# A change to a kernel

A Trainium2 kernel in raw Bass. Each change is traced through the code before it is run; then its result is given, and at the end why.

## The inputs

From the reference program:

~~~python
kernel_name = 'mk_xattn_ffn_d1_seqx_r2_6a9774'
~~~

The reference program's inputs, by name, type and shape:

~~~text
x: float32 [8, 512, 2048]
ctx_4096: float32 [8, 512, 2048]
L0_ffn_gate: float32 [8, 16]
L0_ffn_kernel: float32 [2048, 2048]
L0_ffn_bias: float32 [2048]
L0_ffn_lora_A: float32 [16, 32, 2048]
L0_ffn_lora_B: float32 [16, 2048, 32]
L0_ffn_lora_A_shared: float32 [32, 2048]
L0_ffn_lora_B_shared: float32 [2048, 32]
~~~

## The kernel

This version passes the check below. Parts that the changes do not touch are left out, as marked.

~~~python
from contextlib import ExitStack
import concourse.bass as bass
import numpy as np
from concourse import mybir
FP32 = mybir.dt.float32
FP16 = mybir.dt.float16
F32R = mybir.dt.float32r
U32 = mybir.dt.uint32
ALU = mybir.AluOpType
ACT = mybir.ActivationFunctionType
AXX = mybir.AxisListType.X
P = 128
B, L, D = 8, 512, 2048
TT = L // P
GC = 512
GPB = D // GC
NG = B * GPB
CT = GC // P
HALF = L // 2
TOPK = int(2 * np.log(L))
NT = B * TT
# ... lines 22 to 54 left out
def ahead(b, g, k):
    c = (g + k) // GPB
    return (b + c if c else b), (g + k) % GPB
def piece(b, g, h):
    return 2 * GPB * b + 2 * g + h - GPB * B
def later(b, i):
    return not (isinstance(b, int) and b == 0 and i == 0)
def build(nc, x, ctx, gate, w, bias, lora_ab, lora_as, lora_bsT, fwd_tab, inv_tab, eye, nyq_mask, fwd_pair, out):
    x2 = nc.dram_tensor("x2_scratch", [B, L, D + 1024], FP32).ap()[:, :, 0:D]
# ... lines 64 to 70 left out
    with ExitStack() as outer:
        def sb(name, shape, dt=FP32, where=outer):
            return where.enter_context(nc.sbuf_tensor(name, shape, dt))
        def sem(name, where=outer):
            return where.enter_context(nc.semaphore(name))
# ... lines 76 to 143 left out
        with ExitStack() as st:
# ... lines 145 to 161 left out
            eo = sb("eo", [P, CT, L], FP32, st)
            cr = sb("cr", [P, CT, L], FP32, st)
            wd = sb("wd", [P, CT, L], FP32, st)
            wt = sb("wt", [P, 2, CT, 4, P], FP16, st)
            m16 = sb("m16", [P, CT, 16], FP32, st)
            m12 = sb("m12", [P, CT, TOPK], FP32, st)
            nmax = sb("nmax", [P, CT], FP32, st)
            zsum = sb("zsum", [P, CT], FP32, st)
            rz = sb("rz", [P, CT], FP32, st)
            nyq = sb("nyq", [P, 1], FP32, st)
            wsum = sb("wsum", [P, KT], FP32, st)
            wtop = sb("wtop", [P, 4], FP32, st)
            rsum = sb("rsum", [P, TT], FP32, st)
            nm1 = sb("nm1", [P, TT], FP32, st)
            ssq = sb("ssq", [P, TT], FP32, st)
            eps1 = sb("eps1", [P, 1], FP32, st)
            ve1 = sb("ve1", [P, TT], FP32, st)
            bn1 = sb("bn1", [P, 2 * TT, TT * 6], FP32, st)
            mv1 = sb("mv1", [P, 2 * TT, 2], FP32, st)
            var_eps = sb("var_eps", [P, 2 * TT], FP32, st)
            negmean = sb("negmean", [P, 2 * TT], FP32, st)
            gsc = sb("gsc", [P, 1], FP32, st)
            wc = sb("wc", [P, D // 2], FP32, st)
            wch = sb("wch", [P, D // 2], FP16, st)
            ql = [xg[:, k, 2:4, :].rearrange("p t c -> p (t c)").bitcast(FP16).rearrange("p (t c) -> p t c", c=GC) for k in range(2)]
            w16 = [mi[:, 2 * k:2 * k + 2, :].rearrange("p a c -> p (a c)").bitcast(FP16).rearrange("p (j c) -> p j c", c=L) for k in range(2)]
            wcl = wc[:, :].bitcast(FP16)[:, 0:D // 2]
            ab_sum = ft[:, :, :, :].rearrange("p k s f -> p (k s f)")
            x_first = [mr[:, :, :].rearrange("p a c -> p (a c)"), mi[:, :, :].rearrange("p a c -> p (a c)"),
                       op[:, 0, :, :].rearrange("p a c -> p (a c)"), op[:, 1, :, :].rearrange("p a c -> p (a c)")]
            x_second = [a[:, :, :].rearrange("p a c -> p (a c)") for a in (wd, xv)] + [
                        spe[:, 1, :, :, :].rearrange("p a b c -> p (a b c)")[:, 0:D], spo[:, 1, :, :, :].rearrange("p a b c -> p (a b c)")]
            s_xs = [[sem(f"s_xs{i}{k}", st) for k in range(TT)] for i in range(2)]
            s_gate = sem("s_gate", st)
            gate_ok = sem("gate_ok", st)
            half_ok = sem("half_ok", st)
            var_ok = sem("var_ok", st)
            first_ok = sem("first_ok", st)
            top_spec = sem("top_spec", st)
            row_max = sem("row_max", st)
            top_read = sem("top_read", st)
            s_xr = sem("s_xr", st)
            s_xrow = sem("s_xrow", st)
            s_wc = sem("s_wc", st)
            tab_hi = sem("tab_hi", st)
            tab_lo = sem("tab_lo", st)
            q_norm = sem("q_norm", st)
            cols_ok = sem("cols_ok", st)
            u_sub = sem("u_sub", st)
            u_hi = sem("u_hi", st)
            u_lo = sem("u_lo", st)
            q_fold = sem("q_fold", st)
            q_hi = sem("q_hi", st)
            q_lo = sem("q_lo", st)
            q_spec = sem("q_spec", st)
            c_spec = sem("c_spec", st)
            a_spec = sem("a_spec", st)
            c_out = sem("c_out", st)
            v_out = sem("v_out", st)
            row_sum = sem("row_sum", st)
            row_mean = sem("row_mean", st)
            eps_ok = sem("eps_ok", st)
            cprod = sem("cprod", st)
            cp_sum = sem("cp_sum", st)
            cp_turn = sem("cp_turn", st)
            corr_spec = sem("corr_spec", st)
            corr_out = sem("corr_out", st)
            own = sem("own", st)
            max_ok = sem("max_ok", st)
            nmax_ok = sem("nmax_ok", st)
            top12_ok = sem("top12_ok", st)
            z_ok = sem("z_ok", st)
            rz_ok = sem("rz_ok", st)
# ... lines 235 to 241 stand in the diff
            oprod = sem("oprod", st)
            pair_sum = sem("pair_sum", st)
            op_sum = sem("op_sum", st)
            hi_sum = sem("hi_sum", st)
            out_spec = sem("out_spec", st)
            out_add = sem("out_add", st)
            row_used = sem("row_used", st)
            ve_ok = sem("ve_ok", st)
            rsn_ok = sem("rsn_ok", st)
            s_wx = sem("s_wx", st)
            wx_used = sem("wx_used", st)
            top_ok = sem("top_ok", st)
            topall_ok = sem("topall_ok", st)
            scale_ok = sem("scale_ok", st)
            wch_ok = sem("wch_ok", st)
            wcl_ok = sem("wcl_ok", st)
            with nc.Block() as block:
                @block.sync
                def _(sp):
                    def load_row(b, g):
                        if later(b, g):
                            sp.wait_ge(u_sub, 2 * (GPB * b + g))
                        load_v_row(sp, b, g)
                    def load_query(b, g):
                        sp.wait_ge(q_spec, 4 * (GPB * b + g) - 4)
                        load_x(sp, b, g)
                    def load_context(b, g):
                        sp.wait_ge(a_spec, 4 * (GPB * b + g) - 4)
                        load_ctx(sp, b, g)
                    def load_residual(b, g):
                        sp.dma_start(xv[:, :, :], x_g[b, :, :, g * GC:(g + 1) * GC]).then_inc(s_xr, 16)
                    def load_adapter(b, g):
                        n = GPB * b + g
                        if later(b, g):
                            sp.wait_ge(gate_ok, n)
                        sp.dma_start(wc[:, :], lora_ab[n]).then_inc(s_gate, 16)
                        sp.dma_start(gsc[:, :], gate[0, bass.ds(n, 1)].partition_broadcast(P)).then_inc(s_gate, 16)
                    def load_weights(b, g, h):
                        half_w, k = divmod(piece(b, g, h), KT)
                        sp.dma_start(wc[:, :], w_t[k, :, half_w * (D // 2):(half_w + 1) * (D // 2)]).then_inc(s_wc, 16)
                    def store_weights(b, g, h):
                        m = piece(b, g, h)
                        sp.wait_ge(wch_ok, m + 1)
                        sp.wait_ge(wcl_ok, m + 1)
                        half_w, k = divmod(m, KT)
                        half_cols = slice(half_w * (D // 2), (half_w + 1) * (D // 2))
                        sp.dma_start(w_pair[0, k, :, half_cols], wch[:, :]).then_inc(s_wst, 16)
                        sp.dma_start(w_pair[1, k, :, half_cols], wcl).then_inc(s_wst, 16)
                    def turn_weights(b, g):
                        n = GPB * b + g
# ... lines 292 to 301 stand in the diff
                        sp.wait_ge(row_used, NG - 2 * GPB)
                        sp.dma_start(xt[:, 0, :], x2_g[0, :, 0, :]).then_inc(s_xt[0], 16)
                        sp.dma_start(vl[:, :], ctx[0, L - 1, :].partition_broadcast(P)).then_inc(s_vl, 16)
                        sp.dma_start(xt[:, 1, :], x2_g[0, :, 1, :]).then_inc(s_xt[1], 16)
                    def first_chunk_of_w():
                        for part in range(2):
                            ks = slice(part * KT // 2, (part + 1) * KT // 2)
                            for a, dst in enumerate(("w_hi0", "w_lo0")):
                                sp.dma_start(early[dst][:, ks, :], w_pair[a, ks, :, 0:512].rearrange("k p o -> p k o")).then_inc(s_w[part], 16)
                    def step(b, g, more, lead, far, last, rows, convert):
                        n = GPB * b + g
                        if far:
                            load_row(*ahead(b, g, 3))
                            load_query(*ahead(b, g, 3))
                        if convert:
                            store_weights(b, g, 0)
                        if not convert:
                            sp.wait_ge(row_used, n + 1)
                            sp.dma_start(xrow[:, :], w_t[n]).then_inc(s_wx, 16)
                            load_adapter(b, g)
                        elif rows:
                            sp.wait_ge(row_used, n + 1)
                            nb, nt = ahead(b, g, 1)
                            sp.dma_start(xrow[:, :], x_g[nb + 2, :, nt, :]).then_inc(s_xrow, 16)
                        if convert:
                            sp.wait_ge(s_wst, 32 * piece(b, g, 0) + 32)
                            load_weights(b, g, 1)
                            if last and g == GPB - 2:
                                first_rows_of_x2()
                        if not last:
                            load_context(*ahead(b, g, 4))
                        if convert:
                            store_weights(b, g, 1)
                        if lead:
                            turn_weights(*ahead(b, g, 1))
                        if not convert:
                            sp.wait_ge(wx_used, n + 1)
                            nb, nt = ahead(b, g, 1)
                            sp.dma_start(xrow[:, :], x_g[nb + 2, :, nt, :]).then_inc(s_xrow, 16)
                        if convert:
                            if lead:
                                sp.wait_ge(s_wst, 32 * piece(b, g, 1) + 32)
                                load_weights(*ahead(b, g, 1), 0)
                                if last and g == GPB - 2:
                                    first_chunk_of_w()
                        sp.wait_ge(out_add, 4 * n + 4)
                        sp.dma_start(x2_g[b, :, :, g * GC:(g + 1) * GC], xv[:, :, :]).then_inc(s_st, 16)
                        if lead:
                            sp.wait_ge(s_st, 16 * n + 16)
                            load_residual(*ahead(b, g, 1))
                    sp.dma_start(ft[:, :, :, :], fwd_tab).then_inc(s_ft, 16)
                    sp.dma_start(nyq[:, :], nyq_mask).then_inc(s_ft, 16)
                    load_v_row(sp, 0, 0)
                    load_ctx(sp, 0, 0)
                    for t in range(TT):
                        sp.dma_start(x_first[t], x_g[0, :, t, :]).then_inc(s_xs[0][t], 16)
                    sp.dma_start(fp[:, :, :, :, :], fwd_pair).then_inc(s_tabs, 16)
                    load_row(0, 1)
                    load_ctx(sp, 0, 1)
                    sp.dma_start(it[:, :, :], inv_tab).then_inc(s_tabs, 16)
                    sp.dma_start(ident[:, :], eye).then_inc(s_tabs, 16)
                    for t in range(TT):
                        sp.dma_start(x_second[t], x_g[1, :, t, :]).then_inc(s_xs[1][t], 16)
                    sp.dma_start(xrow[:, :], x_g[2, :, 0, :]).then_inc(s_xrow, 16)
                    sp.wait_ge(a_spec, 4)
                    load_ctx(sp, 0, 2)
                    sp.wait_ge(q_spec, 4)
                    load_x(sp, 0, 2)
                    load_row(0, 2)
                    load_context(0, 3)
                    turn_weights(0, 0)
                    sp.wait_ge(var_ok, 2)
                    load_residual(0, 0)
                    for g in range(GPB):
                        step(0, g, True, True, True, False, True, False)
                    for b in range(1, B // 2):
# ... lines 378 to 381 left out
                    load_weights(B // 2, 0, 0)
                    for g in range(GPB):
                        step(B // 2, g, True, True, True, False, True, True)
                    for g in range(GPB):
                        step(B - 3, g, True, True, True, False, g < GPB - 1, True)
                    for g in range(GPB):
                        step(B - 2, g, True, True, True, False, False, True)
                    for g in range(GPB):
                        step(B - 1, g, g + 2 < GPB, g + 1 < GPB, g + 3 < GPB, True, False, True)
                @block.gpsimd
                def _(pool):
# ... lines 393 to 399 left out
                    def rest_of_u(b, g):
                        m, k = GPB * b + g, g % 2
                        for i, h in enumerate((1, 0)):
# ... lines 403 to 412 left out
                    def rest_of_q(b, g):
                        m, k = GPB * b + g, g % 2
                        pool.wait_ge(q_fold, 2 * m + 2)
                        for h, src in enumerate((qa[:, :, :], xg[:, k, 0:2, :])):
# ... lines 417 to 425 left out
                    def out_sums(b, g):
# ... lines 427 to 429 left out
                        for h, (re, im) in enumerate(((mr, mi), (wd, mr))):
# ... lines 431 to 467 left out
                    def step(b, g, more, lead, far, rows):
                        if more:
                            fold_q(*ahead(b, g, 2))
                        if lead:
                            corr_sums(*ahead(b, g, 1))
                        out_sums(b, g)
                        if far:
                            subtract_row(*ahead(b, g, 3))
                        if rows and g == GPB - 1:
                            next_rows(b)
                        if more:
                            rest_of_q(*ahead(b, g, 2))
                        if far:
                            rest_of_u(*ahead(b, g, 3))
# ... lines 482 to 497 left out
                    with pool.Fori(1, B // 2) as b:
                        for g in range(GPB):
                            step(b, g, True, True, True, True)
                    with pool.Fori(B // 2, B - 2) as b:
                        for g in range(GPB):
                            step(b, g, True, True, True, True)
                    for g in range(GPB):
                        step(B - 2, g, True, True, True, False)
                    for g in range(GPB):
                        if g == GPB - 1:
                            first_of_x2()
                        step(B - 1, g, g + 2 < GPB, g + 1 < GPB, g + 3 < GPB, False)
                @block.scalar
                def _(act):
# ... lines 512 to 525 left out
                            act.wait_ge(s_x[k], 16 * (2 * b + g // 2))
                        for t in range(TT):
                            if first:
                                act.wait_ge(s_xs[0][t], 16)
                            src = x_first[t][:, g * GC:(g + 1) * GC] if first else xg[:, k, t, :]
                            nc.scalar.activation(xg[:, k, t, :], src, ACT.Identity,
                                                 bias=nbb[:, t:t + 1], scale=rsb[:, t:t + 1]).then_inc(q_norm, 1)
                    def high_of_q(b, g):
                        m, k = GPB * b + g, g % 2
                        if later(b, g):
                            act.wait_ge(q_spec, 4 * m)
                        for h, src in enumerate((qa[:, :, :], xg[:, k, 0:2, :])):
                            act.wait_ge(q_fold, 2 * m + h + 1)
                            nc.scalar.activation(qh[:, 2 * h:2 * h + 2, :], src, ACT.Copy).then_inc(q_hi, 1)
                    def high_of_u(b, g, parts=(0, 1)):
                        m, k = GPB * b + g, g % 2
                        if later(b, g):
                            act.wait_ge(a_spec, 4 * m)
                        for i, h in enumerate((1, 0)):
                            if i not in parts:
                                continue
                            act.wait_ge(u_sub, 2 * m + i + 1)
                            nc.scalar.activation(uh[:, 2 * h:2 * h + 2, :], cg[:, k, 2 * h:2 * h + 2, :], ACT.Copy).then_inc(u_hi, 1)
                    def turn_row(b, g):
                        m = GPB * b + g
                        act.wait_ge(cp_sum, 2 * m + 2)
                        nc.scalar.activation(cp[0:1, EI, :], cp[0:1, EI, :], ACT.Copy, scale=-1.0).then_inc(cp_turn, 1)
                    def store_spectrum(b, g, which):
                        m, k = GPB * b + g, g % 2
                        spec, kept = ((a_spec, v_out), (c_spec, c_out))[which]
                        even, odd = TURN[0], TURN[2]
                        if later(b, g) and later(b, g - 1):
                            act.wait_ge(oprod, 8 * m - 12)
                        act.wait_ge(spec, 4 * m + 1)
                        nc.scalar.activation(spe[:, k, which, 0::2, :], ps[:, even, :].unsqueeze(1).broadcast_to([P, 2, GC]),
                                             ACT.Copy).then_inc(kept, 1)
                        act.wait_ge(spec, 4 * m + 2)
                        nc.scalar.activation(spe[:, k, which, 1, :], ps[:, even + 1, :], ACT.Copy, scale=nyq[:, 0:1]).then_inc(kept, 1)
                        act.wait_ge(kept, 4 * m + 1)
                        nc.scalar.activation(spe[0:1, k, which, 2, :], ps[0:1, even + 1, :], ACT.Copy).then_inc(kept, 1)
                        if later(b, g) and later(b, g - 1):
                            act.wait_ge(oprod, 8 * m - 8)
                        act.wait_ge(spec, 4 * m + 4)
                        nc.scalar.activation(spo[:, k, which, :, :], ps[:, odd:odd + 2, :], ACT.Copy, scale=(-1.0, 1.0)[which]).then_inc(kept, 1)
                    def corr_to_sbuf(b, g):
                        m = GPB * b + g
                        if later(b, g):
                            act.wait_ge(w_ready, 4 * m)
                        for j in range(CT):
                            act.wait_ge(corr_spec, 4 * m + j + 1)
                            nc.scalar.activation(eo[:, j, :], ps[:, TURN[j], :], ACT.Copy).then_inc(corr_out, 1)
                    def exponentials(b, g):
                        m = GPB * b + g
                        act.wait_ge(max_ok, m + 1)
                        nc.scalar.activation(nmax[:, :], m16[:, :, 0], ACT.Copy, scale=-1.0 / (QSCALE * TSCALE)).then_inc(nmax_ok, 1)
                        act.wait_ge(nmax_ok, m + 1)
                        for j in range(CT):
                            nc.scalar.activation(ps[:, j, :], cr[:, j, :], ACT.Exp, bias=nmax[:, j:j + 1],
                                                 scale=1.0 / (QSCALE * TSCALE)).then_inc(exp_ok, 1)
                    def sums_of_top(b, g):
                        m = GPB * b + g
                        act.wait_ge(top12_ok, m + 1)
                        for j in range(CT):
                            nc.scalar.activation(m12[:, j, :], m16[:, j, 0:TOPK], ACT.Exp, bias=nmax[:, j:j + 1],
                                                 scale=1.0 / (QSCALE * TSCALE), accum_out=zsum[:, j:j + 1]).then_inc(z_ok, 1)
                    def divide_w(b, g):
                        m = GPB * b + g
                        act.wait_ge(rz_ok, m + 1)
                        for j in range(CT):
                            act.wait_ge(exp_ok, 4 * m + j + 1)
                            nc.scalar.activation(ps[:, j, :], ps[:, j, :], ACT.Copy, scale=rz[:, j:j + 1]).then_inc(w_scaled, 1)
                    def high_of_w(b, g):
                        n = GPB * b + g
                        for j in range(CT):
                            act.wait_ge(w_ready, 4 * n + j + 1)
                            nc.scalar.activation(w16[0][:, j, :], ps[:, j, :], ACT.Copy, scale=WSCALE).then_inc(wt_hi, 1)
                    def weights_high(b, g, h):
                        m = piece(b, g, h)
                        if not (isinstance(m, int) and m == 0):
                            act.wait_ge(s_wst, 32 * m)
                        else:
                            act.wait_ge(scale_ok, 1)
                        act.wait_ge(s_wc, 16 * m + 16)
                        nc.scalar.activation(wch[:, :], wc[:, :], ACT.Copy, scale=w_scale[:, 0:1]).then_inc(wch_ok, 1)
                    def sum_of_weights(b, g):
                        n = GPB * b + g
                        act.wait_ge(s_wx, 16 * n + 16)
                        nc.scalar.activation(xrow[:, :], xrow[:, :], ACT.Abs, accum_out=wsum[:, bass.ds(n, 1)]).then_inc(wx_used, 1)
                    def row_statistics(b, g):
                        n = GPB * b + g
                        if g == 0 and later(b, g):
                            act.wait_ge(rsn_ok, 2 * b)
                        act.wait_ge(s_xrow, 16 * n + 16)
                        nc.scalar.activation(xrow[:, :], xrow[:, :], ACT.Copy, accum_out=rsum[:, g:g + 1]).then_inc(row_sum, 1)
                        act.wait_ge(row_sum, n + 1)
                        nc.scalar.activation(nm1[:, g:g + 1], rsum[:, g:g + 1], ACT.Copy, scale=-1.0 / D).then_inc(row_mean, 1)
                        act.wait_ge(row_mean, n + 1)
                        nc.scalar.activation(xrow[:, :], xrow[:, :], ACT.Square, bias=nm1[:, g:g + 1], accum_out=ssq[:, g:g + 1]).then_inc(row_used, 1)
                        if g == GPB - 1:
                            act.wait_ge(row_used, n + 1)
                            nc.scalar.activation(ve1[:, :], ssq[:, :], ACT.Identity, bias=eps1[:, 0:1], scale=QSCALE ** -2 / D).then_inc(ve_ok, 1)
                    def step(b, g, more, lead, far, rows, convert, first=False):
                        if convert and not first:
                            weights_high(b, g, 0)
                        if more:
                            high_of_q(*ahead(b, g, 2))
                        if rows and not first:
                            row_statistics(b, g)
                        if lead:
                            turn_row(*ahead(b, g, 1))
                        if first:
                            weights_high(b, g, 0)
                            row_statistics(b, g)
                        if far:
                            normalise(*ahead(b, g, 3))
                        if lead:
                            corr_to_sbuf(*ahead(b, g, 1))
                        if more:
                            store_spectrum(*ahead(b, g, 2), 1)
                            store_spectrum(*ahead(b, g, 2), 0)
                        if convert:
                            weights_high(b, g, 1)
                        if lead:
                            exponentials(*ahead(b, g, 1))
                        if far:
                            high_of_u(*ahead(b, g, 3), (0,))
                        if lead:
                            sums_of_top(*ahead(b, g, 1))
                            divide_w(*ahead(b, g, 1))
                            high_of_w(*ahead(b, g, 1))
                        if far:
                            high_of_u(*ahead(b, g, 3), (1,))
                        if not convert:
                            sum_of_weights(b, g)
                    act.wait_ge(s_ft, 32)
                    nc.scalar.activation(fth[:, :, :, :], ft[:, :, :, :], ACT.Copy).then_inc(tab_hi, 1)
                    nc.scalar.activation(fnh[:, :, :, :], ft[:, :, OR:OI + 1, :], ACT.Copy, scale=-1.0).then_inc(tab_hi, 1)
                    act.wait_ge(tab_lo, 1)
                    nc.scalar.activation(fnl[:, :, :, :], ftl[:, :, OR:OI + 1, :], ACT.Copy, scale=-1.0).then_inc(tab_hi, 1)
                    high_of_u(0, 0)
                    store_spectrum(0, 0, 1)
                    normalise(0, 0)
                    high_of_q(0, 0)
                    store_spectrum(0, 0, 0)
                    normalise(0, 1)
                    high_of_u(0, 1)
                    turn_row(0, 0)
                    high_of_q(0, 1)
                    corr_to_sbuf(0, 0)
                    act.wait_ge(var_ok, 2)
                    store_spectrum(0, 1, 1)
                    store_spectrum(0, 1, 0)
                    exponentials(0, 0)
                    sums_of_top(0, 0)
                    divide_w(0, 0)
                    high_of_w(0, 0)
                    high_of_u(0, 2)
                    normalise(0, 2)
                    act.wait_ge(eps_ok, 2)
                    for g in range(GPB):
                        step(0, g, True, True, True, True, False)
                    with act.Fori(1, B // 2) as b:
                        for g in range(GPB):
                            step(b, g, True, True, True, True, False)
                    for g in range(GPB):
                        step(B // 2, g, True, True, True, True, True, g == 0)
                    for g in range(GPB):
                        step(B - 3, g, True, True, True, True, True)
                    for g in range(GPB):
                        step(B - 2, g, True, True, True, False, True)
                    for g in range(GPB):
                        step(B - 1, g, g + 2 < GPB, g + 1 < GPB, g + 3 < GPB, False, True)
                    act.wait_ge(vl_ok, 1)
                    act.wait_ge(nb_ok, 1)
                    nc.scalar.activation(h[:, :], xt[:, 0, :], ACT.Identity, bias=nb2[:, 0:1], scale=rs2[:, 0:1]).then_inc(h_ok, 1)
                    act.wait_ge(h_ok, 1)
                    act.wait_ge(corr_spec, 4 * NG)
                    for q in range(2):
                        if q:
                            act.wait_ge(s_hh, 16)
                        nc.scalar.activation(h16[:, :], h[:, q * D // 2:(q + 1) * D // 2], ACT.Copy).then_inc(hi_ok, 1)
                        act.wait_ge(hi_ok, q + 1)
                        act.dma_start_transpose(early["h_hi0"][:, q * KT // 2:(q + 1) * KT // 2, :], h16[:, :]).then_inc(s_hh, 16)
                        act.wait_ge(lo_ok, q + 1)
                        act.dma_start_transpose(early["h_lo0"][:, q * KT // 2:(q + 1) * KT // 2, :], h_rest[q]).then_inc(s_hl[q], 16)
                @block.tensor
                def _(pe):
                    def forward_u(kind, k, part, fresh):
                        for r in range(2):
                            row = 2 * part + r
                            if fresh or kind < OR:
                                high, rest = fth[:, r, kind, :], ftl[:, r, kind, :]
                            else:
                                high, rest = fnh[:, r, kind - OR, :], fnl[:, r, kind - OR, :]
                            for i, (tab, val) in enumerate(((high, uh[:, row, :]), (rest, uh[:, row, :]), (high, cgl[:, k, row, :]))):
                                last = nc.tensor.matmul(ps[:, TURN[kind], :], tab, val, start=(fresh and r == 0 and i == 0),
                                                        stop=(r == 1 and i == 2), skip_group_check=not fresh)
                        return last
                    def forward_pair(bank, kind, pair, part):
                        for k in range(2):
                            for i, (tab, val) in enumerate(((0, 0), (1, 0), (0, 1))):
                                last = nc.tensor.matmul(ps[:, bank, :], fp[:, tab, k, kind, :], pair[val][:, 2 * part + k, :],
                                                        start=(k == 0 and i == 0), stop=(k == 1 and i == 2))
                        return last
                    def c_spectrum(b, g):
                        m, k = GPB * b + g, g % 2
                        pe.wait_ge(u_lo, 2 * m + 1)
                        for i in range(4):
                            if later(b, g):
                                pe.wait_ge(corr_out, 4 * m - 3 + i)
                            forward_u(i, k, 1, True).then_inc(c_spec, 1)
                    def v_spectrum(b, g):
                        m, k = GPB * b + g, g % 2
                        pe.wait_ge(u_lo, 2 * m + 2)
                        for i in range(4):
                            pe.wait_ge(c_out, 4 * m + (1, 3, 4, 4)[i])
                            forward_u(i, k, 0, False).then_inc(a_spec, 1)
                    def q_spectrum(b, g):
                        m, k = GPB * b + g, g % 2
                        pe.wait_ge(q_lo, 2 * m + 2)
                        if later(b, g) and not later(b, g - 1):
                            pe.wait_ge(cprod, 4)
                        for i in range(4):
                            if later(b, g) and later(b, g - 1):
                                pe.wait_ge(out_add, 4 * m - 7 + i)
                            forward_pair(4 + i, i, (qh, ql[k]), i // 2).then_inc(q_spec, 1)
                    def forward_w(bank, kind, part):
                        dst = ps[:, bank, :].rearrange("p (j c) -> p j c", c=P)
                        for k in range(2):
                            for i, (tab, val) in enumerate(((0, 0), (1, 0), (0, 1))):
                                last = nc.tensor.matmul(dst, fp[:, tab, k, kind, :], wt[:, val, :, 2 * part + k, :],
                                                        start=(k == 0 and i == 0), stop=(k == 1 and i == 2))
                        return last
                    def top_to_row():
                        pe.wait_ge(top_ok, 1)
                        nc.tensor.transpose(ps[0:1, 3, 0:P], wtop[:, 0:1], ident[:, :]).then_inc(top_spec, 1)
                    def top_to_all():
                        pe.wait_ge(row_max, 1)
                        nc.tensor.matmul(ps[:, 3, P:P + 1], ones[0:1, :], wtop[0:1, 1:2], start=True, stop=True).then_inc(topall_ok, 1)
                    def weight_spectra(b, g, lead, scale):
# ... lines 766 to 773 stand in the diff
                            if scale and i == 1:
                                top_to_all()
                            if scale and i == 3:
                                pe.wait_ge(top_read, 1)
                            forward_w(i, (ER, EI)[i % 2], i // 2).then_inc(w_spec, 1)
                        if lead:
                            pe.wait_ge(cprod, 4 * n + 8)
                        else:
                            pe.wait_ge(out_add, 4 * n)
                        for i in range(4):
                            forward_w(4 + i, (OR, OI)[i % 2], i // 2).then_inc(w_spec, 1)
                    def correlation(b, g):
                        m = GPB * b + g
                        pe.wait_ge(cp_turn, m + 1)
                        if not later(b, g):
                            pe.wait_ge(v_out, 4)
                        for j in range(CT):
                            if later(b, g):
                                pe.wait_ge(oprod, 8 * m - (6 if j < 2 else 4))
                            for h in range(2):
                                for i in range(2):
                                    s = 2 * h + i
                                    last = nc.tensor.matmul(ps[:, TURN[j], h * HALF:(h + 1) * HALF], cp[:, s, j * P:(j + 1) * P],
                                                            it[:, s, :], start=(i == 0), stop=(i == 1))
                            last.then_inc(corr_spec, 1)
                    def output(b, g):
                        n = GPB * b + g
                        pe.wait_ge(hi_sum, 2 * n + 2)
                        for t in TURN:
                            pe.wait_ge(op_sum, 6 * n + (4 if t > 1 else 6))
                            for s in range(4):
                                last = nc.tensor.matmul(ps[:, 4 + TURN[t], :], it[:, s, (t % 2) * P:(t % 2 + 1) * P], op[:, t // 2, s, :],
                                                        start=(s == 0), stop=(s == 3))
                            last.then_inc(out_spec, 1)
                    def step(b, g, more, lead, scale=False):
                        if lead:
                            q_spectrum(*ahead(b, g, 1))
                        weight_spectra(b, g, lead, scale)
                        if lead:
                            correlation(*ahead(b, g, 1))
                        if more:
                            c_spectrum(*ahead(b, g, 2))
                            v_spectrum(*ahead(b, g, 2))
                        output(b, g)
                    pe.wait_ge(tab_hi, 3)
                    pe.wait_ge(tab_lo, 1)
                    c_spectrum(0, 0)
                    v_spectrum(0, 0)
                    pe.wait_ge(s_tabs, 48)
                    q_spectrum(0, 0)
                    correlation(0, 0)
                    c_spectrum(0, 1)
                    v_spectrum(0, 1)
                    for g in range(GPB):
                        step(0, g, True, True)
                    pe.wait_ge(eps_ok, 2)
                    for b in range(1, B // 2):
                        for g in range(GPB):
                            step(b, g, True, True)
                    for g in range(GPB):
                        step(B // 2, g, True, True, g == 0)
                    for b in range(B // 2 + 1, B - 1):
                        for g in range(GPB):
                            step(b, g, True, True)
                    for g in range(GPB):
                        step(B - 1, g, g + 2 < GPB, g + 1 < GPB)
                @block.vector
                def _(dve):
                    def corr_products(b, g):
                        m, k = GPB * b + g, g % 2
                        dve.wait_ge(v_out, 4 * m + 4)
                        dve.wait_ge(q_spec, 4 * m + 2)
                        nc.vector.tensor_tensor(eo[:, 0:2, :], ps[:, 4:6, :], spe[:, k, 0, 0:2, :], ALU.mult).then_inc(cprod, 1)
                        if later(b, g):
# ... lines 848 to 898 left out
                    def w_rest(b, g):
                        n = GPB * b + g
                        for j in range(CT):
                            dve.wait_ge(wt_hi, 4 * n + j + 1)
                            nc.vector.scalar_tensor_tensor(out=w16[1][:, j, :], in0=ps[:, j, :], scalar=WSCALE, in1=w16[0][:, j, :],
                                                           op0=ALU.mult, op1=ALU.subtract).then_inc(wt_lo, 1)
                    def products_even(b, g):
                        n, k = GPB * b + g, g % 2
                        split = "p (a r) c -> p a r c"
                        both = ps[:, 0:4, :].rearrange(split, a=2)
# ... lines 909 to 911 left out
                        dve.wait_ge(w_spec, 8 * n + 4)
                        nc.vector.tensor_tensor(mr[:, :, :].rearrange(split, a=2), both, spe[:, k, :, 0:2, :], ALU.mult).then_inc(oprod, 1)
                        nc.vector.tensor_tensor(mi[:, :, :].rearrange(split, a=2), both, spe[:, k, :, 1:3, :], ALU.mult).then_inc(oprod, 1)
                        nc.vector.tensor_tensor(mhr[:, :, :], ps[:, 0:2, :], spe[:, k, 1, 0:2, :], ALU.mult).then_inc(oprod, 1)
                        nc.vector.tensor_tensor(mhi[:, :, :], ps[:, 0:2, :], spe[:, k, 1, 1:3, :], ALU.mult).then_inc(oprod, 1)
                    def products_odd(b, g, lead):
                        n, k = GPB * b + g, g % 2
                        split = "p (a r) c -> p a r c"
                        both = ps[:, 4:8, :].rearrange(split, a=2)
                        dve.wait_ge(w_spec, 8 * n + 8)
                        nc.vector.tensor_tensor(wd[:, :, :].rearrange(split, a=2), both, spo[:, k, :, :, :], ALU.mult).then_inc(oprod, 1)
# ... lines 923 to 926 left out
                        nc.vector.tensor_tensor(mr[:, :, :].rearrange(split, a=2), both, spo[:, k, :, ::-1, :], ALU.mult).then_inc(oprod, 1)
# ... lines 928 to 934 left out
                    def top_lags(b, g, convert, adapter=None, output=None):
# ... lines 936 to 948 left out
                        for i, j in enumerate((1, 2, 3, 0)):
# ... lines 950 to 971 left out
                    def add_output(b, g, banks):
                        n = GPB * b + g
                        dve.wait_ge(s_xr, 16 * n + 16)
                        for i, t in enumerate(TURN):
# ... lines 976 to 999 left out
                    def step(b, g, lead, convert, first=False, last_sum=False):
                        if not convert and later(b, g):
                            add_adapter(*ahead(b, g, -1))
                        if first:
                            largest_of_row()
                        if lead:
                            corr_products(*ahead(b, g, 1))
# ... lines 1007 to 1016 left out
                        if lead:
                            top_lags(*ahead(b, g, 1), (b, g) if convert else None, (b, g) if last_sum else None, (b, g))
                            w_rest(*ahead(b, g, 1))
# ... lines 1020 to 1031 left out
                    for part, src in enumerate((qa[:, :, :], xg[:, 0, 0:2, :])):
# ... lines 1033 to 1043 left out
                    with dve.Fori(1, B // 2 - 1) as b:
                        for g in range(GPB):
                            step(b, g, True, False)
                    for g in range(GPB):
                        step(B // 2 - 1, g, True, False, False, g == GPB - 1)
                    largest_of_rows()
                    for g in range(GPB):
                        step(B // 2, g, True, True, g == 0)
                    with dve.Fori(B // 2 + 1, B - 1) as b:
                        for g in range(GPB):
                            step(b, g, True, True)
                    for g in range(GPB):
                        step(B - 1, g, g + 1 < GPB, True)
        mid.close()
        with ExitStack() as st:
# ... lines 1059 to 1110 left out
            with nc.Block() as block:
                out_t = out.rearrange("b (t p) c -> b p t c", p=P)
                @block.sync
                def _(sp):
# ... lines 1115 to 1139 left out
                    def load_w(c, part):
                        ks = slice(part * KT // 2, (part + 1) * KT // 2)
                        cols = slice(c * 512, (c + 1) * 512)
                        for a, dst in enumerate((w_hi[c], w_lo[c])):
# ... lines 1144 to 1159 left out
                    def step(b, t, more, gated):
# ... lines 1161 to 1172 left out
                        if more:
                            sp.wait_ge(s_out[t % 2], 16 * (2 * b + t // 2 + 1))
                            load(*ahead(b, t, 2))
                            if t == TT - 2 and not (isinstance(b, int) and b == B - 1):
# ... lines 1177 to 1180 left out
                    with sp.Fori(1, B - 1) as b:
                        for t in range(TT):
                            step(b, t, True, True)
                    for t in range(TT):
                        step(B - 1, t, t + 2 < TT, False)
# ... lines 1186 to 1188 left out
                def _(pool):
# ... lines 1190 to 1207 left out
                    with pool.Fori(1, B) as b:
# ... lines 1209 to 1212 left out
                def _(act):
# ... lines 1214 to 1250 left out
                    def step(b, t, more):
                        high_of_ax(b, t)
                        if more:
                            normalise(*ahead(b, t, 1))
                            if t == TT - 1:
                                high_of_ab(b + 1)
                            high_of_h(*ahead(b, t, 1))
# ... lines 1258 to 1262 left out
                    for b in range(1, B - 1):
                        for t in range(TT):
                            step(b, t, True)
                    for t in range(TT):
                        step(B - 1, t, t + 1 < TT)
                @block.tensor
                def _(pe):
# ... lines 1270 to 1324 left out
                    def step(b, t, more, gated):
# ... lines 1326 to 1331 left out
                        if more:
                            adapter_in(*ahead(b, t, 1))
# ... lines 1334 to 1339 left out
                    for b in range(1, B - 1):
                        for t in range(TT):
                            step(b, t, True, True)
                    for t in range(TT):
                        step(B - 1, t, t + 1 < TT, False)
                @block.vector
                def _(dve):
# ... lines 1347 to 1440 left out
                    def step(b, t, more, gated):
                        n, nxt = TT * b + t, ahead(b, t, 1)
# ... lines 1443 to 1482 left out
                    with dve.Fori(1, B - 1) as b:
                        for t in range(TT):
                            step(b, t, True, True)
                    for t in range(TT):
                        step(B - 1, t, t + 1 < TT, False)
def kernel(x, ctx_4096, L0_ffn_gate, L0_ffn_kernel, L0_ffn_bias, L0_ffn_lora_A, L0_ffn_lora_B,
# ... lines 1489 to 1513 left out
    args.append(nc.dram_tensor("out", (B, L, D), FP32, kind="ExternalOutput").ap())
# ... lines 1515 to 1517 left out
~~~

## The check

Each version is built for the chip and then run in the instruction-level simulator with its race detector on. The run must end, and the outputs must be finite and agree with the reference within bounds. A version can fail by a data race, a semaphore race, a deadlock, NaN or inf, wrong values, a read of memory that it has not written, or a refusal by the build. The simulator fills memory that was never written with NaN and refuses most reads of bytes that still belong to an earlier tile.

## Change 1, to the kernel above

~~~diff
--- before.py
+++ after.py
@@ -235,7 +235,7 @@
             exp_ok = sem("exp_ok", st)
             w_scaled = sem("w_scaled", st)
             w_ready = sem("w_ready", st)
-            s_wt = [[sem(f"s_wt{a}{k}", st) for k in range(2)] for a in range(2)]
+            s_wt = [sem(f"s_wt{a}", st) for a in range(2)]
             wt_hi = sem("wt_hi", st)
             wt_lo = sem("wt_lo", st)
             w_spec = sem("w_spec", st)
@@ -292,10 +292,9 @@
                         if later(b, g):
                             sp.wait_ge(w_spec, 8 * n)
                         for a, split in enumerate((wt_hi, wt_lo)):
-                            for k in range(2):
-                                sp.wait_ge(split, 4 * n + 2 * k + 2)
-                                sp.dma_start_transpose(wt[:, a, 2 * k:2 * k + 2, :, :].rearrange("p j l c -> p (j l) c"),
-                                                       w16[a][:, 2 * k:2 * k + 2, :].rearrange("p j l -> p (j l)")).then_inc(s_wt[a][k], 16)
+                            sp.wait_ge(split, 4 * n + 4)
+                            sp.dma_start_transpose(wt[:, a, :, :, :].rearrange("p j l c -> p (j l) c"),
+                                                   w16[a].rearrange("p j l -> p (j l)")).then_inc(s_wt[a], 16)
                     def first_rows_of_x2():
                         sp.wait_ge(q_spec, 4 * NG)
                         sp.wait_ge(a_spec, 4 * NG)
@@ -766,8 +765,7 @@
                         n = GPB * b + g
                         pe.wait_ge(wt_lo, 4 * n + 4)
                         for a in range(2):
-                            for k in range(2):
-                                pe.wait_ge(s_wt[a][k], 16 * n + 16)
+                            pe.wait_ge(s_wt[a], 16 * n + 16)
                         if scale:
                             top_to_row()
                         for i in range(4):
~~~

### Trace

1. The diff, in order.
 - Semaphores: `s_wt` goes from a 2x2 grid to a list of two, `s_wt0` and `s_wt1`.
 - SP `turn_weights`: two transposes per `a`, over half of the rows j each, become one over all four. It reads `w16[a]` (bytes of `mi`), writes `wt[:, a]`, waits on `wt_hi` or `wt_lo` at `4 * n + 4`, and increments `s_wt[a]` by 16.
 - PE `weight_spectra`: four waits become two, at `16 * n + 16`.

2. Shapes. `w16[a]` takes two rows of `mi`, 2*512 fp32 = 1024 words = 2048 fp16, viewed as [128, 4, 512]. The rearrange gives [128, 2048], 4096 contiguous bytes per partition. The destination `wt[:, a, :, :, :]` is [128, 4, 4, 128], turned into [128, 16, 128]. 2048 columns are 16 blocks of 128, so the counts agree. `w16[a]` is already an access pattern, so `.rearrange` without a slice is as valid as after one.

3. Does each block land where it did? Before, k=0 put blocks 0..7 (j=0,1) in `wt` j=0,1, and k=1 put blocks 8..15 in j=2,3. Now block 4j+l goes to (j, l) for j=0..3, the same cell. `forward_w` reads `wt[:, val, :, 2 * part + k, :]`, with j free and l picked, and finds the same data.

4. Legality of the larger transpose. It is issued from SP, has 2-byte elements, 128 partitions and an SBUF destination, all as the Trainium skill's DMA page requires. The offset of `wt[:, 1]` is 4*4*128*2 = 4096 bytes, which keeps the 32-byte alignment of the base. For descriptors, the skill's limit is 65,535 per engine; 4 KiB per partition over 128 partitions, even at one descriptor per element, is 262,144 elements over 16 engines = 16,384. A width limit on one transpose is not stated by the skill.

5. Are all source bytes written when it starts? `high_of_w` increments `wt_hi` once per j, four per group: n=0 gives 4, n=15 gives 64, n=31 gives 128. The wait `4 * n + 4` asks for exactly these. `w_rest` increments `wt_lo` the same way on `w16[1]`. Each increment sits on the writing instruction, so reaching the full count means that every row is written.

6. Semaphore counts. One DMA of 16 per `a` per group: n=0 gives 16, n=15 gives 256, n=31 gives 512. Can two DMAs on one `s_wt[a]` be in flight, so that partial counts mix? The transposes of n start after `sp.wait_ge(w_spec, 8 * n)`. `w_spec` reaches 8n only after the spectra of n-1, which stand behind `pe.wait_ge(s_wt[a], 16 * (n-1) + 16)`. So the earlier DMA has fully landed, and for n=0 there is none. Before the change the two k halves had separate semaphores; merging them would have mixed counts only had both DMAs stayed, and one was removed.

7. Overwriting `wt`: PE reads of n-1 are complete at `w_spec` 8n, which SP waits for. Overwriting `mi`: `products_even` writes it after `dve.wait_ge(w_spec, 8 * n + 4)`, and those matmuls come after PE waited on both `s_wt`. Both reads of `w16` are therefore finished. The opening `x_first[1]` use of `mi` is not touched by the change.

8. Deadlock? The old SP sequence was `wt_hi` 4n+2, 4n+4, `wt_lo` 4n+2, 4n+4; the new one is 4n+4, 4n+4. The largest values are unchanged. Do the last `w_rest` rows need a transpose of the same group? `w_rest` waits only on `wt_hi`, and `high_of_w` only on `w_ready`; neither printed body waits for `s_wt`. SP thus issues nothing later than it had to already.

9. Two transposing streams. The skill warns of corruption when SP and ACT transposes are in flight together. In the first Block ACT issues `dma_start_transpose` only at the tail, after `vl_ok`, `nb_ok`, `h_ok` and `corr_spec` 4*NG. `corr_spec` alone precedes group 31's weights, and the writers of `vl_ok` and `nb_ok` are not printed, so full separation cannot be shown. The change leaves these waits alone. Group 31's `lo` transpose still begins after `wt_lo` 128, as its second half did, though it is now longer.

10. Left-over names: every printed use of `s_wt[a][k]` is converted. Two fewer semaphores and no new buffer mean no growth in space.

11. Weighing. No fault was found. The riskiest new access is the 2048-column transpose of `w16[a]`, closed for data by `sp.wait_ge(split, 4 * n + 4)` and for its readers by `pe.wait_ge(s_wt[a], 16 * n + 16)`. What remains is an unstated width rule and the tail overlap. The forecast is a pass.

Verdict before the run: it passes the check (chance of passing: 90 in 100).

### Result

The version passed the check.

## Why change 1 passed

A near version failed with a data race:

~~~text
RaceCondition: Serialization hazard (transpose DMA then transpose DMA): the earlier instruction completes at semaphore $183 >= 16 and engine SP has only waited for $183 >= 0 when the current instruction issues; two descriptor streams (different issuing engines or SWDGE queues) may have crossbar transposes in flight at the same time. On trn2 both complete with status ok while whole source rows can land in the wrong columns of both destinations. Make that engine wait for the value the earlier instruction completes at, its full completion count: a smaller count, or waiting only until the earlier instruction has issued, is not enough.
Earlier instruction:
[cut]
~~~

From that version to this one (the hunks that bear on the fault; 3 others are left out):

~~~diff
--- before.py
+++ after.py
@@ -292,8 +292,8 @@
                         if later(b, g):
                             sp.wait_ge(w_spec, 8 * n)
-                        for k in range(2):
-                            sp.wait_ge(wt_lo, 4 * n + 2 * k + 2)
-                            sp.dma_start_transpose(wt[:, 1, 2 * k:2 * k + 2, :, :].rearrange("p j l c -> p (j l) c"),
-                                                   w16[1][:, 2 * k:2 * k + 2, :].rearrange("p j l -> p (j l)")).then_inc(s_wt[1][k], 16)
+                        for a, split in enumerate((wt_hi, wt_lo)):
+                            sp.wait_ge(split, 4 * n + 4)
+                            sp.dma_start_transpose(wt[:, a, :, :, :].rearrange("p j l c -> p (j l) c"),
+                                                   w16[a].rearrange("p j l -> p (j l)")).then_inc(s_wt[a], 16)
                     def first_rows_of_x2():
                         sp.wait_ge(q_spec, 4 * NG)
@@ -599,12 +599,4 @@
                             act.wait_ge(w_ready, 4 * n + j + 1)
                             nc.scalar.activation(w16[0][:, j, :], ps[:, j, :], ACT.Copy, scale=WSCALE).then_inc(wt_hi, 1)
-                    def turn_high(b, g):
-                        n = GPB * b + g
-                        if later(b, g):
-                            act.wait_ge(w_spec, 8 * n)
-                        for k in range(2):
-                            act.wait_ge(wt_hi, 4 * n + 2 * k + 2)
-                            act.dma_start_transpose(wt[:, 0, 2 * k:2 * k + 2, :, :].rearrange("p j l c -> p (j l) c"),
-                                                    w16[0][:, 2 * k:2 * k + 2, :].rearrange("p j l -> p (j l)")).then_inc(s_wt[0][k], 16)
                     def weights_high(b, g, h):
                         m = piece(b, g, h)
@@ -661,5 +653,4 @@
                             divide_w(*ahead(b, g, 1))
                             high_of_w(*ahead(b, g, 1))
-                            turn_high(*ahead(b, g, 1))
                         if far:
                             high_of_u(*ahead(b, g, 3), (1,))
@@ -688,5 +679,4 @@
                     divide_w(0, 0)
                     high_of_w(0, 0)
-                    turn_high(0, 0)
                     high_of_u(0, 2)
                     normalise(0, 2)
~~~

The change keeps every transpose of `turn_weights` on SP; it only joins two halves into one per `a`. The joined copy needs all four rows, and `sp.wait_ge(split, 4 * n + 4)` supplies them. PE reads `wt` only after `pe.wait_ge(s_wt[a], 16 * n + 16)`, and `sp.wait_ge(w_spec, 8 * n)` keeps the next group's copy from overwriting it or sharing its semaphore while in flight.

The easiest thing to break is the single transposing stream. In the near version ACT issued the `w16[0]` transposes in `turn_high` and SP the `w16[1]` ones. SP waited for `wt_lo`, which shows that `w_rest` has run, not that ACT's transposes have landed. The message says this: the earlier transpose completes at `$183 >= 16`, and SP has waited only for `>= 0`. The pair is likely ACT's high half, on one of `s_wt[0][k]`, against SP's low half. Here `for a, split in enumerate((wt_hi, wt_lo))` issues both from SP.

The rule is in the message and in the Trainium skill's DMA page: transposes from two streams need the earlier one's full completion count. The page reports whole source rows in the wrong columns with status ok, measured on trn2, so the near version's hazard is real on the chip; neither version was run there.

The trace in hindsight. The forecast was right. Steps 5 and 6 decided the data and count questions; step 9 named the stream rule but looked only at the tail, and did not use what steps 1 and 4 say, that the transposes of `turn_weights` are issued from SP.

Step 8 is false: "SP thus issues nothing later than it had to already". The first high half could issue at `wt_hi` 4n+2 and the first low half at `wt_lo` 4n+2; both now wait for 4n+4. No deadlock follows, since neither `high_of_w` nor `w_rest` waits on `s_wt`.

Step 9 rested on the left-out writers of `vl_ok` and `nb_ok`. The pass settles the build's acceptance of the 2048-column transpose and the detector's silence on the tail; behaviour on a chip was not run.

To carry over. When DMA transposes are merged or moved between SP and ACT, list the issuing engine of each, and where two streams meet require that the later transpose be ordered after the earlier transpose's full completion count; a wait on the source data's writer does not by itself give that order.
